# A change to a kernel

A Trainium2 kernel in Tile for eight cores. Each change is traced through the code before it is run; then its result is given, and at the end why.

## The inputs

From the reference program:

~~~python
kernel_name = 'mk_prb_d2_jaxref_r8_cb4391'
~~~

The reference program's inputs, by name, type and shape, before any split over the cores:

~~~text
L0_attn_x: bfloat16 [2, 1024, 128]
L0_attn_ln_w: bfloat16 [128]
L0_attn_ln_b: bfloat16 [128]
L0_attn_qkv_w: bfloat16 [384, 128]
L0_attn_qkv_b: bfloat16 [384]
L0_attn_out_w: bfloat16 [128, 128]
L0_attn_out_b: bfloat16 [128]
L0_ffn_gate_w: bfloat16 [128, 64]
L0_ffn_gate_b: bfloat16 [64]
L0_ffn_w1: bfloat16 [64, 128, 512]
L0_ffn_b1: bfloat16 [64, 512]
L0_ffn_w2: bfloat16 [64, 512, 128]
L0_ffn_b2: bfloat16 [64, 128]
L1_attn_W_rvk: bfloat16 [384, 128]
L1_attn_W_out: bfloat16 [128, 128]
L1_attn_time_decay: bfloat16 [128]
L1_attn_time_first: bfloat16 [128]
L1_ffn_Wg: bfloat16 [128, 8]
L1_ffn_W1: bfloat16 [8, 128, 256]
L1_ffn_b1: bfloat16 [8, 256]
L1_ffn_W2: bfloat16 [8, 256, 128]
L1_ffn_b2: bfloat16 [8, 128]
~~~

## The kernel

This version passes the check below. Parts that the changes do not touch are left out, as marked.

~~~python
import numpy as np
import ml_dtypes
import concourse.bass as bass
from concourse import mybir
F32 = mybir.dt.float32
BF = mybir.dt.bfloat16
I32 = mybir.dt.int32
AF = mybir.ActivationFunctionType
OP = mybir.AluOpType
AX = mybir.AxisListType
GROUPS = [list(range(8))]
LN2 = 0.6931471805599453
def input_shard_spec():
    e8 = ("core_a", "core_b", "hbm")
    return {
        "L0_ffn_w1": (e8, None, None),
        "L0_ffn_b1": (e8, None),
        "L0_ffn_w2": (e8, None, None),
        "L0_ffn_b2": (e8, None),
    }
def _consts():
    r = np.arange(128)
    ident = np.eye(128)
    us = (r[:, None] < r[None, :]).astype(np.float32)
    ones = np.ones((128, 128))
# ... lines 26 to 57 left out
def kernel(tc, ins, outs):
# ... lines 59 to 61 left out
    V, S, G, T = nc.vector, nc.scalar, nc.gpsimd, nc.tensor
    cb_np, cf_np, c8_np, ct_np, io_np, wt_np = _consts()
    d_cb = nc.inline_tensor(cb_np, "k_cb")
    scr = nc.dram_tensor("k_scr", [128, 2048], BF)
# ... lines 66 to 70 left out
    with tc.sbuf_pool(name="sb", bufs=1) as sb, \
# ... lines 72 to 76 left out
        def st(shape, dt, name):
            return sb.tile(shape, dt, name=name)
        def ps1(shape=(128, 512), dt=F32):
            return pM.tile(list(shape), dt, name="m", tag="m")
        cols = [0.0]
        def MM(o, lhsT, rhs, **kw):
            n = 1
            for d in rhs.shape[1:]:
                n *= d
            cols[0] += n * lhsT.shape[0] / 128.0
            T.matmul(o, lhsT=lhsT, rhs=rhs, **kw)
        def ps2():
            return pS.tile([128, 1024], F32, name="S", tag="S")
# ... lines 90 to 155 left out
        ident = cb[:, 0:128]
        blk8 = cb[:, 128:256]
        us = cb[:, 256:384]
        ones = cb[:, 384:512]
# ... lines 160 to 168 left out
        def keep(o):
            MM(o[:, 0:256], lhsT=zw[:, 0:1].to_broadcast([128, 128]), rhs=ident[:, 0:1].to_broadcast([128, 256]), start=False, stop=False, skip_group_check=True)
        v32 = st([128, 8, 16, 32], BF, "v32")
        V.memset(v32[:], 0.0)
        V.memset(v32[:, :, :, 8:9], 1.0)
        def warm(n):
            t = ps1()
            for _ in range(n):
                T.matmul(t[:], lhsT=zw[:, 0:1].to_broadcast([128, 128]), rhs=zw[:, 0:1].to_broadcast([128, 512]), start=True, stop=True, skip_group_check=True)
        def stats(x_ap, n, name):
# ... lines 179 to 190 left out
            return mean, v
        def rstd(v, n, name, scale=1.0 / 128, eps=0):
            t = st([128, n], F32, name + "l")
            r = st([128, n], F32, name + "r")
            S.activation(t[:], v[:], AF.Ln, bias=epsc[:, eps:eps + 1], scale=scale)
            S.activation(r[:], t[:], AF.Exp, scale=-0.5)
            return r
        man = tc.manual_schedule(engines={mybir.EngineType.PE, mybir.EngineType.Activation, mybir.EngineType.DVE})
        man.__enter__()
        warm(5)
        pw = ps1([128, 1024], BF)
        for a in range(3):
            T.transpose(pw[:, a * 128:(a + 1) * 128], qw[:, a, :], ident)
        wqT = st([128, 3, 128], BF, "wqT")
        S.copy(wqT[:].rearrange("p a b -> p (a b)"), pw[:, 0:384])
        lnwf = st([128, 2], F32, "lnwf")
        V.tensor_copy(lnwf[:], lnw[:])
        slot = list(range(8)) + list(range(10, 18))
# ... lines 209 to 216 left out
        def bn10(lo, hi):
            for i in range(lo, hi):
                V.bn_stats(s6a[:, i, :], xs[:, (i + 8) % 10, :])
        def stats10(lo, hi):
            z = slice(lo, hi)
            V.tensor_tensor(ad[:, z], s6a[:, z, 1], s6a[:, z, 4], op=OP.subtract)
            V.tensor_tensor(av[:, z], s6a[:, z, 2], s6a[:, z, 5], op=OP.add)
            V.scalar_tensor_tensor(ad[:, z], ad[:, z], 32.0, ad[:, z], op0=OP.mult, op1=OP.mult)
            V.tensor_tensor(av[:, z], av[:, z], ad[:, z], op=OP.add)
            V.tensor_tensor(am[:, z], s6a[:, z, 1], s6a[:, z, 4], op=OP.add)
            V.tensor_scalar(am[:, z], am[:, z], 0.5, None, op0=OP.mult)
        def rs10(lo, hi):
            z = slice(lo, hi)
            S.activation(al[:, z], av[:, z], AF.Ln, bias=epsc[:, 1:2], scale=(1 + 1e-5) / 128)
            S.activation(ar[:, z], al[:, z], AF.Exp, scale=-0.5)
        s6b = st([128, 8, 6], F32, "s6b")
        sm2 = st([128, 8], F32, "sm2")
        sv2 = st([128, 8], F32, "sv2")
        sd2 = st([128, 8], F32, "sd2")
        rl = st([128, 8], F32, "rl")
        r1b = st([128, 8], F32, "r1b")
        def bn8(lo, hi):
            for i in range(lo, hi):
                V.bn_stats(s6b[:, i, :], xs[:, 10 + i, :])
        def stats8():
            V.tensor_tensor(sd2[:], s6b[:, :, 1], s6b[:, :, 4], op=OP.subtract)
            V.tensor_tensor(sv2[:], s6b[:, :, 2], s6b[:, :, 5], op=OP.add)
            V.scalar_tensor_tensor(sd2[:], sd2[:], 32.0, sd2[:], op0=OP.mult, op1=OP.mult)
            V.tensor_tensor(sv2[:], sv2[:], sd2[:], op=OP.add)
            V.tensor_tensor(sm2[:], s6b[:, :, 1], s6b[:, :, 4], op=OP.add)
            V.tensor_scalar(sm2[:], sm2[:], 0.5, None, op0=OP.mult)
        xn2 = st([128, 10, 128], BF, "xn2")
        hT = st([128, 1280], BF, "hT")
        def h_t(lo, n, act):
            pt = pO.tile([128, 1024], BF, name="hq", tag="O") if n == 2 and lo >= 6 else ps1([128, 1024], BF)
            for i in range(n):
                T.transpose(pt[:, i * 128:(i + 1) * 128], xn2[:, lo + i, :], ident)
            if act:
                S.activation(hT[:, lo * 128:(lo + n) * 128], pt[:, 0:n * 128], AF.Identity, bias=lnwf[:, 1:2], scale=lnwf[:, 0:1])
            else:
                V.tensor_scalar(hT[:, lo * 128:(lo + n) * 128], pt[:, 0:n * 128], lnwf[:, 0:1], lnwf[:, 1:2], op0=OP.mult, op1=OP.add)
        def qk_bias(w, n, two):
            if two:
                t = ps2()
                u, ss = t[:, 0:n], t[:, 512:512 + n]
            elif n == 256:
                t = ps1()
                u, ss = t[:, 0:n], t[:, 256:256 + n]
            else:
                u, ss = ps1()[:], ps1()[:]
            T.matmul(u, lhsT=qbr[:, w * 128:(w + 1) * 128], rhs=ones[:, 0:1].to_broadcast([128, n]), start=True, stop=False)
            return u, ss
        def qk_norm(dst, w, src, n, name, uss):
            u, ss = uss
            T.matmul(u, lhsT=wqT[:, w, :], rhs=src, start=False, stop=True)
            yield
            sq = st([128, n], BF, name + "sq")
            S.activation(sq[:], u, AF.Square)
            yield
            T.matmul(ss, lhsT=blk8, rhs=sq[:], start=True, stop=True)
            lg = st([128, n], F32, name + "lg")
            S.activation(lg[:], ss, AF.Ln, scale=65536.0)
            rn = st([128, n], F32, name + "rn")
            S.activation(rn[:], lg[:], AF.Exp, scale=-0.5, bias=epsc[:, 2:3])
            V.scalar_tensor_tensor(dst, rn[:], 1e12, u, op0=OP.min, op1=OP.mult)
            yield
        qT = st([128, 256], BF, "qT")
        kT = st([128, 1024], BF, "kT")
# ... lines 285 to 288 left out
        def logits(i0):
            pl = lps[i0] = ps1()
            for i in range(4):
                MM(pl[:, i * 72:(i + 1) * 72], lhsT=xT[:, i0 + i, :], rhs=gch[:], start=True, stop=False)
                MM(pl[:, i * 72:(i + 1) * 72], lhsT=xT[:, i0 + i, :], rhs=gcl[:], start=False, stop=True)
        def lgraw(i0):
            S.copy(lgt[:, i0:i0 + 4, :].rearrange("p i e -> p (i e)"), lps[i0][:, 0:288])
        def r_all():
            S.activation(al[:], av[:], AF.Ln, bias=epsc[:, 0:1], scale=1.0 / 128)
            S.activation(r1[:], al[:], AF.Exp, scale=-0.5)
        def x_mm(k):
            pt = ps1([128, 1024], BF)
            for i in range(8):
                T.transpose(pt[:, i * 128:(i + 1) * 128], xs[:, slot[8 * k + i], :], ident)
            return pt
        def x_cp(pt, k, q, n):
            S.copy(xT[:, 8 * k + q:8 * k + q + n, :].rearrange("p a b -> p (a b)"), pt[:, q * 128:(q + n) * 128])
        def v_proj(k):
            pv = ps1()
            for i in range(4):
                T.matmul(pv[:, i * 128:(i + 1) * 128], lhsT=hT[:, (4 * k + i) * 128:(4 * k + i + 1) * 128], rhs=wqT[:, 2, :], start=True, stop=True)
            V.tensor_copy(v32[:, 4 * k:4 * k + 4, :, 0:8], pv[:].rearrange("p (i h d) -> p i h d", i=4, d=8))
        fz = [pO.tile([128, 512], F32, name="fz", tag="O")]
        def fill(n):
            for _ in range(n):
                T.matmul(fz[0][:, 0:128], lhsT=zw[:, 0:1].to_broadcast([128, 128]), rhs=zw[:, 0:1].to_broadcast([128, 128]), start=True, stop=True, skip_group_check=True)
# ... lines 315 to 321 left out
        bk = qk_bias(1, 256, True)
        pg = ps1()
        T.matmul(pg[:, 0:72], lhsT=ones, rhs=gw[:], start=True, stop=True)
        gc = st([128, 72], F32, "gc")
        gch = st([128, 72], BF, "gch")
        gcl = st([128, 72], BF, "gcl")
        def xn2_v(p):
            i = (p + 8) % 10
            V.tensor_scalar(xn2[:, i, :], xs[:, i, :], am[:, p:p + 1], ar[:, p:p + 1], op0=OP.subtract, op1=OP.mult)
        V.scalar_tensor_tensor(gc[:], pg[:, 0:72], -1.0 / 128, gw[:], op0=OP.mult, op1=OP.add)
        V.tensor_copy(gch[:], gc[:])
        V.tensor_tensor(gcl[:], gc[:], gch[:], op=OP.subtract)
        bn10(4, 6)
        for p in range(4):
            xn2_v(p)
        p1 = x_mm(1)
        x_cp(p1, 1, 0, 4)
        fill(3)
        logits(0)
        fill(2)
        h_t(8, 2, True)
        bn10(6, 8)
        h_t(0, 2, False)
        lgraw(0)
        x_cp(p1, 1, 4, 4)
        fz[0] = pO.tile([128, 512], F32, name="fz", tag="O")
        fill(2)
        gq = qk_norm(qT[:], 0, hT[:, 1024:1280], 256, "q", bq)
        gk = qk_norm(kT[:, 0:256], 1, hT[:, 0:256], 256, "k0", bk)
        next(gq)
        next(gk)
        next(gq)
        next(gk)
        bn10(8, 10)
        stats10(4, 10)
        logits(4)
        logits(8)
        fill(3)
        bn8(0, 2)
        rs10(4, 10)
        lgraw(4)
        for p in range(4, 8):
            xn2_v(p)
        next(gq)
        for v in range(4):
            V.tensor_scalar(qm[:, :, v, :], qT[:].rearrange("p (h t) -> p h t", h=2), cf[:, 12 + v:13 + v], 0.0, op0=OP.mult, op1=OP.add)
        for v in range(4, 8):
            G.tensor_scalar(qm[:, :, v, :], qT[:].rearrange("p (h t) -> p h t", h=2), cf[:, 12 + v:13 + v], 0.0, op0=OP.mult, op1=OP.add)
        next(gk)
        h_t(2, 4, False)
        kb = qk_bias(1, 512, False)
        lgraw(8)
        r_all()
        bn8(2, 4)
        fill(4)
        def second_keys():
            g = qk_norm(kT[:, 256:768], 1, hT[:, 256:768], 512, "k1", kb)
            next(g)
            for p in (8, 9):
                xn2_v(p)
            h_t(6, 2, False)
            v_proj(0)
            bn8(4, 8)
            yield
            next(g)
            v_proj(1)
            stats8()
            logits(12)
            yield
            next(g)
            lgraw(12)
            route_a()
            yield
            S.activation(rl[:], sv2[:], AF.Ln, bias=epsc[:, 0:1], scale=1.0 / 128)
            S.activation(r1b[:], rl[:], AF.Exp, scale=-0.5)
            g = qk_norm(kT[:, 768:1024], 1, hT[:, 768:1024], 256, "k2", qk_bias(1, 256, False))
            next(g)
            next(g)
            route_b()
            yield
            next(steps)
            next(g)
            for i in range(16):
                G.tensor_scalar(xn[:, i, :], xs[:, slot[i], :], sr[:, i:i + 1], nmr[:, i:i + 1], op0=OP.mult, op1=OP.add)
            S.activation(wd[:], tdf[:, 0:1], AF.Exp)
            G.tensor_scalar(wd[:], wd[:], -1.0, 0.0, op0=OP.mult, op1=OP.add)
            G.tensor_copy(uf[:], tdf[:, 1:2])
            yield
        sr = st([128, 16], F32, "sr")
        nmr = st([128, 16], F32, "nmr")
        xn = st([128, 16, 128], BF, "xn")
        gbf = st([128, 72], F32, "gbf")
        wT = st([128, 5, 128], BF, "wT")
        owT, roT = wT[:, 0, :], wT[:, 4, :]
        obF = st([128, 128], F32, "obF")
        base = st([128, 2, 128], F32, "base")
        wd = st([128, 1], F32, "wd")
        uf = st([128, 1], F32, "uf")
        tw = st([128, 256], F32, "tw")
        wB = st([128, 256], F32, "wB")
        def scale_max(E, i0, r_):
            E.tensor_tensor(lgt[:, i0:i0 + 8, :], lgt[:, i0:i0 + 8, :], r_.unsqueeze(2).to_broadcast([128, 8, 72]), op=OP.mult)
            E.tensor_tensor(lgt[:, i0:i0 + 8, :], lgt[:, i0:i0 + 8, :], gbf[:].unsqueeze(1).to_broadcast([128, 8, 72]), op=OP.add)
            for i in range(i0, i0 + 8):
                V.max(t8[:, i, :], lgt[:, i, 0:64])
        def route_a():
            G.tensor_copy(gbf[:], gbb[:])
            G.tensor_copy(sr[:, 0:8], r1[:, 2:10])
            scale_max(G, 0, sr[:, 0:8])
        def route_b():
            G.tensor_copy(sr[:, 8:16], r1b[:])
            scale_max(V, 8, r1b[:])
            G.tensor_tensor(nmr[:, 0:8], am[:, 2:10], r1[:, 2:10], op=OP.mult)
            G.tensor_tensor(nmr[:, 8:16], sm2[:], r1b[:], op=OP.mult)
            for z in (slice(0, 8), slice(8, 16)):
                G.tensor_scalar(nmr[:, z], nmr[:, z], -1.0, 0.0, op0=OP.mult, op1=OP.add)
            G.memset(b1[:], 0.0)
            nc.sync.dma_start(out=b1[0:8, :], in_=ins["L0_ffn_b1"][:, :])
            G.memset(b2[:], 0.0)
            nc.sync.dma_start(out=b2[0:8, :], in_=ins["L0_ffn_b2"][:, :])
# ... lines 442 to 445 left out
        def consts2():
            pw2 = ps1([128, 1024], BF)
            T.transpose(pw2[:, 0:128], ow[:], ident)
            for a in range(3):
                T.transpose(pw2[:, (1 + a) * 128:(2 + a) * 128], rw[:, a, :], ident)
            T.transpose(pw2[:, 512:640], row[:], ident)
            V.tensor_copy(wT[:].rearrange("p a b -> p (a b)"), pw2[:, 0:640])
            yield
            po = ps1()
            T.matmul(po[:, 0:128], lhsT=qb[:, 0:1].to_broadcast([128, 128]), rhs=owT, start=True, stop=True)
            V.tensor_tensor(obF[:], po[:, 0:128], obb[:], op=OP.add)
            for h in range(2):
                V.tensor_scalar(base[:, h, :], xs[:, 8 + h, :], am[:, h:h + 1], r1[:, h:h + 1], op0=OP.subtract, op1=OP.mult)
            V.tensor_tensor(base[:], base[:], xs[:, 8:10, :], op=OP.add)
            V.tensor_tensor(base[:], base[:], obF[:].unsqueeze(1).to_broadcast([128, 2, 128]), op=OP.add)
            V.tensor_scalar(tw[:], cf[:, 20:276], wd[:, 0:1], None, op0=OP.mult)
            V.tensor_scalar(wB[:], cf[:, 20:276], 0.0, wd[:, 0:1], op0=OP.mult, op1=OP.add)
        rcv = st([128, 8, 256], BF, "rcv")
        def moe():
            mk = st([128, 16, 8], BF, "mk")
            V.tensor_tensor(mk[:], lgt[:, :, 64:72], t8[:, :, 2:3].to_broadcast([128, 16, 8]), op=OP.is_ge)
            eg = st([128, 16, 11], F32, "eg")
            G.tensor_tensor(eg[:, :, 0:8], lgt[:, :, 64:72], t8[:, :, 0:1].to_broadcast([128, 16, 8]), op=OP.subtract)
            G.tensor_tensor(eg[:, :, 8:11], t8[:, :, 0:3], t8[:, :, 0:1].to_broadcast([128, 16, 3]), op=OP.subtract)
            yield 0
            mkp = mk[:].rearrange("p (k j) e -> p k j e", j=2)
            pt_ = ps1()
            MM(pt_[:, 0:128], lhsT=mk[:].rearrange("p i e -> p (i e)"), rhs=ones, start=True, stop=True)
            totB = st([128, 128], BF, "totB")
            V.tensor_copy(totB[:], pt_[:, 0:128])
            pp = ps1()
            pp4 = pp[:, 0:128].rearrange("p (k j e) -> p k j e", j=2, e=8)
            for j in range(2):
                MM(pp4, lhsT=us, rhs=mkp[:, :, j:j + 1, :].to_broadcast([128, 8, 2, 8]), start=(j == 0), stop=False, skip_group_check=True)
            MM(pp4[:, :, 1, :], lhsT=ident, rhs=mkp[:, :, 0, :], start=False, stop=False, skip_group_check=True)
            yield 0
            MM(pp[:, 0:128], lhsT=totB[:], rhs=wt[:], start=False, stop=True, skip_group_check=True)
            posm = st([128, 2, 8, 8], BF, "posm")
            for j in range(2):
# ... lines 485 to 488 left out
            P = st([128, 2, 8, 64, 8], BF, "P")
            it3 = iota_c[:].rearrange("p (c e) -> p c e", e=8)
            def pbuild(eng, j, k0, n):
                eng.tensor_tensor(P[:, j, k0:k0 + n, :, :], posm[:, j, k0:k0 + n, :].unsqueeze(2).to_broadcast([128, n, 64, 8]),
                                  it3.unsqueeze(1).to_broadcast([128, n, 64, 8]), op=OP.is_equal)
            pbuild(V, 0, 0, 2)
            pbuild(V, 1, 0, 2)
            ppt = ps1([128, 1024], BF)
            for j in range(2):
                T.transpose(ppt[0:64, j * 128:(j + 1) * 128], posx[:, j, :, :].rearrange("p e k -> p (e k)"), ident)
            posT = st([64, 128, 2], BF, "posT")
            V.tensor_copy(posT[:].rearrange("q p j -> q j p"), ppt[0:64, 0:256].rearrange("q (j p) -> q j p", j=2))
            nc.sync.dma_start(out=scr[:, :].rearrange("(c e) (k t) -> (e k) c t", e=8, k=8),
                              in_=posT[:].rearrange("q p j -> q (p j)").unsqueeze(1).to_broadcast([64, 16, 256]))
            PB = st([128, 8, 256], BF, "PB")
            for hb in range(2):
                src0 = bat * 4 if hb == 0 else (1 - bat) * 4
                nc.sync.dma_start(out=PB[:, 4 * hb:4 * hb + 4, :].rearrange("p k t -> p (k t)"), in_=scr[:, bass.ds(src0 * 256, 1024)])
            for k0, n in ((2, 3), (5, 3)):
                for j in range(2):
                    pbuild(V, j, k0, n)
            yield 0
            c2 = consts2()
            pb = ps1()
            order = [(k, j) for k in range(8) for j in range(2)]
            for i, (k, j) in enumerate(order):
                MM(pb[:], lhsT=xn[:, 2 * k + j, :], rhs=P[:, j, k, :, :].rearrange("p c e -> p (c e)"), start=(i == 0), stop=(i == 15))
                if i == 7:
                    S.activation(eg[:], eg[:], AF.Exp)
                    gd = st([128, 16], F32, "gd")
                    V.tensor_reduce(gd[:], eg[:, :, 8:11], axis=AX.X, op=OP.add)
# ... lines 520 to 524 left out
                if i in (9, 11, 13):
                    next(c2, None)
                if i % 2 == 1:
                    yield 0
            bufT = st([128, 64, 8], BF, "bufT")
            V.tensor_copy(bufT[:].rearrange("p c e -> p (c e)"), pb[:])
            PT = st([128, 4, 2048], BF, "PT")
            for s in range(4):
                V.tensor_scalar(PT[:, s, :], PB[:].rearrange("p k t -> p (k t)"), cf[:, s:s + 1], None, op0=OP.is_equal)
            yield 0
            hTs = st([128, 4, 64, 8], BF, "hTs")
            phs = []
            def ffn1(ht):
                ph = ps1()
                MM(ph[:], lhsT=b1[:, ht::4], rhs=ind_e, start=True, stop=False, skip_group_check=True)
                for e in range(8):
                    MM(ph[:, e::8], lhsT=w1[:, e, ht::4], rhs=bufT[:, :, e], start=False, stop=(e == 7), skip_group_check=True)
                phs.append(ph)
            def gelu(ht):
                S.activation(hTs[:, ht, :, :].rearrange("p c e -> p (c e)"), phs[ht][:], AF.Gelu)
            for ht in range(3):
                ffn1(ht)
                yield 0
            for ht in range(3):
                gelu(ht)
            pgs = ps2()
            for s in range(4):
                for i, (k, j) in enumerate(order):
                    MM(pgs[:, s * 8:(s + 1) * 8], lhsT=P[:, j, k, s * 16:(s + 1) * 16, :].rearrange("p c e -> p (c e)"),
                             rhs=gt[:, 2 * k + j, :], start=(i == 0), stop=(i == 15))
            gsm = st([128, 4, 8], F32, "gsm")
# ... lines 556 to 561 left out
            for _ in range(2):
                keep(obuf[max(obuf)])
            py = ps1()
            MM(py[:], lhsT=b2[:], rhs=ind_e, start=True, stop=False, skip_group_check=True)
            for ht in range(4):
                for e in range(8):
                    MM(py[:, e::8], lhsT=w2[:, e, ht, :], rhs=hTs[:, ht, :, e], start=False, stop=(e == 7 and ht == 3), skip_group_check=True)
            yT = st([128, 512], BF, "yT")
            V.tensor_copy(yT[:], py[:])
            yield 0
            pyt = ps1([128, 1024], BF)
            for s in range(4):
                T.transpose(pyt[:, s * 128:(s + 1) * 128], yT[:, s * 128:(s + 1) * 128], ident)
            y = st([128, 4, 128], BF, "y")
            for s in range(4):
                V.tensor_scalar(y[:, s, :], pyt[:, s * 128:(s + 1) * 128], gsl[:, s:s + 1], None, op0=OP.mult)
            yield 0
            snd = st([128, 8, 256], BF, "snd")
            for k in range(4):
                pc = ps1()
                for i in range(4):
                    ti = 4 * k + i
                    for s in range(4):
                        MM(pc[:, i * 128:(i + 1) * 128], lhsT=PT[:, s, (ti // 2) * 256 + ti % 2:(ti // 2) * 256 + 256:2],
                                 rhs=y[:, s, :], start=(s == 0), stop=(s == 3))
                    if i % 2 == 1:
                        yield 0
                V.tensor_copy(snd[:, 2 * k:2 * k + 2, :].rearrange("p c f -> p (c f)"), pc[:])
            with tc.collective(replica_groups=GROUPS, shared_outs=[rcv[:]], sems=1) as cc:
                (sem,) = cc.sems
                n = cc.remote_dma_broadcast_einops(rcv[:], snd[:], remote_sem=sem, rearrange="R p S f -> S p R f")
                cc.wait_inc(sem, n, acquire=[rcv[:]])
        Pf = st([128, 257], F32, "Pf")
        Af = st([128, 257], F32, "Af")
        Bf = st([128, 257], F32, "Bf")
        G.memset(Pf[:, 0:1], -1.0e38)
        G.memset(Af[:, 0:1], 0.0)
        G.memset(Bf[:, 0:1], 0.0)
        M0 = st([128, 256], F32, "M0")
        N0 = st([128, 256], F32, "N0")
        D0 = st([128, 256], F32, "D0")
        SG = st([128, 256], F32, "SG")
        MR = st([128, 256], F32, "MR")
        x1m = st([128, 2, 128], F32, "x1m")
        xb = st([128, 2, 128], F32, "xb")
        def finish_attention(half):
            oh = wk.tile([128, 512], BF, name="oh")
            ol = wk.tile([128, 512], BF, name="ol")
            if half == 0:
                of = st([128, 512], F32, "of")
                S.copy(of[:], obuf[0][:])
                yield
                G.tensor_copy(oh[:], of[:])
                G.tensor_tensor(ol[:], of[:], oh[:], op=OP.subtract)
            else:
                V.tensor_copy(oh[:], obuf[1][:])
                V.tensor_tensor(ol[:], obuf[1][:], oh[:], op=OP.subtract)
            yield
            pq = ps1()
            for g in range(4):
                MM(pq[:, g * 128:(g + 1) * 128], lhsT=oh[:, g * 128:(g + 1) * 128], rhs=ident, start=True, stop=False)
                MM(pq[:, g * 128:(g + 1) * 128], lhsT=ol[:, g * 128:(g + 1) * 128], rhs=ident, start=False, stop=True)
            O3 = pq[:].rearrange("p (h d) -> p h d", d=32)
            rd = wk.tile([128, 16], F32, name="rd")
            V.reciprocal(rd[:], O3[:, :, 8])
            on = wk.tile([128, 128], BF, name="on")
            V.tensor_tensor(on[:].rearrange("p (h d) -> p h d", d=8), O3[:, :, 0:8], rd[:].unsqueeze(2).to_broadcast([128, 16, 8]), op=OP.mult)
            ok = wk.tile([128, 16], F32, name="ok")
            V.tensor_scalar(ok[:], O3[:, :, 8], 1e-20, None, op0=OP.is_ge)
            V.scalar_tensor_tensor(ok[:], O3[:, :, 8], 1e20, ok[:], op0=OP.is_le, op1=OP.mult)
            V.tensor_reduce(okc[:, half:half + 1], ok[:], axis=AX.X, op=OP.add)
            yield
            project(on, half)
            yield
        def project(on, half):
            pt = ps1([128, 1024], BF)
            T.transpose(pt[:, 0:128], on[:], ident)
            onT = wk.tile([128, 128], BF, name="onT")
            V.tensor_copy(onT[:], pt[:, 0:128])
            px = ps1()
            MM(px[:, 0:128], lhsT=onT[:], rhs=owT, start=True, stop=True)
            V.tensor_tensor(xb[:, half, :], px[:, 0:128], base[:, half, :], op=OP.add)
        okc = st([128, 2], F32, "okc")
        def true_max_attention():
            onA = [xn2[:, h, :] for h in range(2)]
            with tc.For_i(0, 8) as v:
                for half in range(2):
                    qd = xn2[:, 2 + half, :]
                    V.tensor_copy(qd, qm[:, half, bass.ds(v, 1), :].rearrange("p o t -> p (o t)"))
                    for gi in range(2):
                        s_ = ps2()
                        for c in range(2):
                            T.matmul(s_[:, c * 512:(c + 1) * 512], lhsT=qd[64 * gi:64 * gi + 64, :],
                                     rhs=kT[64 * gi:64 * gi + 64, c * 512:(c + 1) * 512], start=True, stop=True)
                        mx = wk.tile([128, 1], F32, name="mx")
                        V.tensor_reduce(mx[:], s_[:], axis=AX.X, op=OP.max)
                        V.tensor_scalar(mx[:], mx[:], -float(8 ** 0.5), None, op0=OP.mult)
                        ex = ep.tile([128, 1024], BF, name="E", tag="E")
                        S.activation(ex[:], s_[:], AF.Exp, bias=mx[:, 0:1], scale=float(8 ** 0.5))
                        pt = ps1([128, 1024], BF)
                        for j in range(8):
                            T.transpose(pt[:, j * 128:(j + 1) * 128], ex[:, j * 128:(j + 1) * 128], ident)
                        eT = ep.tile([128, 1024], BF, name="ET", tag="E")
                        V.tensor_copy(eT[:], pt[:])
                        po = ps1()
                        for j in range(8):
                            T.matmul(po[:, 0:9], lhsT=eT[:, j * 128:(j + 1) * 128],
                                     rhs=v32[:, j, bass.ds(v + 8 * gi, 1), 0:9].rearrange("p o d -> p (o d)"), start=(j == 0), stop=(j == 7))
                        rz = wk.tile([128, 1], F32, name="rz")
                        V.reciprocal(rz[:], po[:, 8:9])
                        V.tensor_scalar(onA[half][:, bass.ds(v * 8 + 64 * gi, 8)], po[:, 0:8], rz[:, 0:1], None, op0=OP.mult)
            for half in range(2):
                project(onA[half], half)
        units = [(half, 2 * jj + j, gp) for half in range(2) for jj in range(4) for gp in range(2) for j in range(2)]
        stile, etile = {}, {}
        def a_s(u):
            half, j, gp = units[u]
            s_ = ps2()
            for gi in range(2):
                MM(s_[:, gi * 512:(gi + 1) * 512], lhsT=kT[64 * gi:64 * gi + 64, j * 128:(j + 1) * 128],
                   rhs=qm[64 * gi:64 * gi + 64, half, 4 * gp:4 * gp + 4, :].rearrange("p v t -> p (v t)"), start=True, stop=True)
            stile[u] = s_
        def a_exp(u):
            e_ = ep.tile([128, 2, 4, 128], BF, name="E", tag="E")
            S.activation(e_[:].rearrange("p g v t -> p (g v t)"), stile[u][:], AF.Exp, scale=float(8 ** 0.5))
            etile[u] = e_
        def a_pv(u):
            half, j, gp = units[u]
            if u % 16 == 0:
                obuf[half] = pO.tile([128, 512], F32, name="O", tag="O")
            for gi in range(2):
                g = 2 * gi + gp
                cols[0] += 128
                for v in range(4):
                    T.matmul(obuf[half][32 * v:32 * v + 32, g * 128:(g + 1) * 128], lhsT=v32[:, j, 4 * g + v, :], rhs=etile[u][:, gi, v, :],
                        start=(j == 0 and g == 0), stop=(j == 7), skip_group_check=True)
        obuf = {}
        steps = moe()
        sk = second_keys()
        fin0 = finish_attention(0)
        hold, live = 0, True
        a_s(0)
        for u in range(32):
            cols[0] = 0.0
            a_exp(u)
            if u < 31:
                a_s(u + 1)
            next(sk, None)
            if u == 18:
                a_pv(16)
            if u > 0 and u != 17:
                a_pv(u - 1)
            if u < 6:
                pass
            elif live and hold == 0:
                try:
                    hold = next(steps)
                except StopIteration:
                    live = False
            else:
                hold = max(0, hold - 1)
            if u in (17, 18, 24, 26, 27):
                next(fin0, None)
            if u > 0 and u != 17:
                while cols[0] < (1100 if u < 6 else 1050):
                    keep(obuf[max(obuf)])
        a_pv(31)
        for _ in steps:
            pass
        for _ in finish_attention(1):
            pass
        okb = st([128, 1], BF, "okb")
        V.tensor_tensor(okb[:], okc[:, 0:1], okc[:, 1:2], op=OP.add)
        pk_ = ps1()
        T.matmul(pk_[0:1, 0:1], lhsT=okb[:], rhs=ones[:, 0:1], start=True, stop=True)
        oki = st([1, 1], I32, "oki")
        V.tensor_copy(oki[:], pk_[0:1, 0:1])
        warm(3)
        man.__exit__(None, None, None)
        n_ok = nc.values_load(oki[0:1, 0:1], min_val=0, max_val=4096)
        with tc.If(n_ok < 4096):
            true_max_attention()
        man2 = tc.manual_schedule(engines={mybir.EngineType.PE, mybir.EngineType.Activation, mybir.EngineType.DVE})
        man2.__enter__()
        px = ps1()
        for r in range(8):
            T.matmul(px[:, 0:256], lhsT=ident, rhs=rcv[:, r, :], start=(r == 0), stop=(r == 7))
        x1 = st([128, 2, 128], F32, "x1")
        V.tensor_tensor(x1[:].rearrange("p h d -> p (h d)"), px[:, 0:256], xb[:].rearrange("p h d -> p (h d)"), op=OP.add)
        mv = st([128, 2, 2], F32, "mv")
        s6 = st([128, 2, 6], F32, "s6")
        for h in range(2):
            V.bn_stats(s6[:, h, :], x1[:, h, :])
        for h in range(2):
            V.bn_aggr(mv[:, h, :], s6[:, h, :])
        rs = st([128, 2], F32, "rs")
        S.activation(rs[:], mv[:, :, 1], AF.Ln, bias=epsc[:, 0:1])
        S.activation(rs[:], rs[:], AF.Exp, scale=-0.5)
        xh = st([128, 2, 128], BF, "xh")
        xw = st([128, 2, 128], F32, "xw")
        nm = st([128, 2], F32, "nm")
        for h in range(2):
            V.tensor_scalar(xh[:, h, :], x1[:, h, :], mv[:, h, 0:1], rs[:, h:h + 1], op0=OP.subtract, op1=OP.mult)
        V.scalar_tensor_tensor(nm[:], mv[:, :, 0], -1.0, rs[:], op0=OP.mult, op1=OP.mult)
        warm(4)
        pt = ps1([128, 1024], BF)
        for h in range(2):
            T.transpose(pt[:, h * 128:(h + 1) * 128], xh[:, h, :], ident)
        xnT = st([128, 256], BF, "xnT")
        V.tensor_copy(xnT[:].rearrange("c (p h) -> c h p", h=2), pt[:, 0:256].rearrange("c (h p) -> c h p", h=2))
        for h in range(2):
            G.tensor_scalar(xw[:, h, :], x1[:, h, :], rs[:, h:h + 1], nm[:, h:h + 1], op0=OP.mult, op1=OP.add)
        xl = st([128, 2, 128], BF, "xl")
        G.tensor_tensor(xl[:], xw[:], xh[:], op=OP.subtract)
        kvr = ps2()
        k_, v_, r_ = kvr[:, 0:256], kvr[:, 512:768], kvr[:, 768:1024]
        T.matmul(k_, lhsT=wT[:, 3, :], rhs=xnT[:], start=True, stop=True)
        T.matmul(r_, lhsT=wT[:, 1, :], rhs=xnT[:], start=True, stop=True)
        T.matmul(v_, lhsT=wT[:, 2, :], rhs=xnT[:], start=True, stop=True)
        hm = st([128, 2, 8, 256], BF, "hm")
        pzs = []
        def zmm(i):
            q, t = i // 2, i % 2
            pz = ps1()
            T.matmul(pz[:], lhsT=mb1[:, t::2], rhs=sel8.rearrange("k (e t) -> k e t", e=8)[:, 2 * q:2 * q + 2, 0:1].to_broadcast([128, 2, 256]), start=True, stop=False, skip_group_check=True)
            for e in range(2):
                T.matmul(pz[:, e * 256:(e + 1) * 256], lhsT=m1[:, 2 * q + e, t::2], rhs=xnT[:], start=False, stop=(e == 1), skip_group_check=True)
            pzs.append(pz)
        def zrelu(i, dve=False):
            q, t = i // 2, i % 2
            dst = hm[:, t, 2 * q:2 * q + 2, :].rearrange("p e t -> p (e t)")
            if dve:
                V.tensor_scalar(dst, pzs[i][:], 0.0, None, op0=OP.max)
            else:
                S.activation(dst, pzs[i][:], AF.Relu)
        ea = st([128, 4, 256], F32, "ea")
# ... lines 798 to 802 left out
        S.activation(sa[:], r_, AF.Abs)
        S.activation(SG[:], sa[:], AF.Exp, scale=-1.0)
        for i in range(3):
            zmm(i)
        zrelu(0)
        zrelu(1)
        G.tensor_copy(cs[:, 0:1], Pf[:, 256:257])
        V.tensor_tensor(ea[:, 1, :], k_, Pf[:, 1:257], op=OP.subtract)
        S.activation(ee[:, 1, :], ea[:, 1, :], AF.Exp)
        V.scalar_tensor_tensor(ea[:, 0, :], Pf[:, 0:256], wd[:, 0:1], Pf[:, 1:257], op0=OP.add, op1=OP.subtract)
        S.activation(ee[:, 0, :], ea[:, 0, :], AF.Exp)
        V.scalar_tensor_tensor(M0[:], k_, uf[:, 0:1], Pf[:, 0:256], op0=OP.add, op1=OP.max)
        zmm(3)
# ... lines 816 to 821 left out
        with tc.collective(replica_groups=GROUPS, shared_outs=[ca[:]], sems=1) as cc:
            (sem,) = cc.sems
            n = cc.remote_dma_broadcast_einops(ca[:], cs[:], remote_sem=sem, repeat="R p f -> S p R f")
            cc.wait_inc(sem, n, acquire=[ca[:]])
        V.scalar_tensor_tensor(ea[:, 3, :], k_, uf[:, 0:1], M0[:], op0=OP.add, op1=OP.subtract)
        G.tensor_tensor(ea[:, 2, :], Pf[:, 0:256], M0[:], op=OP.subtract)
        TM = st([128, 256], F32, "TM")
        G.tensor_tensor(TM[:], tw[:], M0[:], op=OP.subtract)
        ptl = pO.tile([128, 1024], BF, name="ptl", tag="O")
        for h in range(2):
            T.transpose(ptl[:, h * 128:(h + 1) * 128], xl[:, h, :], ident)
        xlT = st([128, 256], BF, "xlT")
        zrelu(2)
# ... lines 835 to 838 left out
        plg = pO.tile([128, 512], F32, name="plg", tag="O")
        for h in range(2):
            T.matmul(plg[:, 8 * h:8 * h + 8], lhsT=xnT[:, h::2], rhs=wg[:], start=True, stop=False)
            T.matmul(plg[:, 8 * h:8 * h + 8], lhsT=xlT[:, 128 * h:128 * h + 128], rhs=wg[:], start=False, stop=True)
        lg = st([128, 2, 8], F32, "lg")
        g8 = st([128, 2, 8], F32, "g8")
        ge = st([128, 2, 8], F32, "ge")
        gs = st([128, 2], F32, "gs")
        gk = st([128, 2, 8], F32, "gk")
        S.activation(ee[:, 3, :], ea[:, 3, :], AF.Exp)
        V.tensor_copy(lg[:].rearrange("p h e -> p (h e)"), plg[:, 0:16])
        for h in range(2):
            V.max(g8[:, h, :], lg[:, h, :])
        V.tensor_tensor(ge[:], lg[:], g8[:, :, 0:1].to_broadcast([128, 2, 8]), op=OP.subtract)
        S.activation(ge[:], ge[:], AF.Exp)
        S.activation(ee[:, 2, :], ea[:, 2, :], AF.Exp)
        zrelu(4)
        zmm(6)
        S.activation(SG[:], SG[:], AF.Ln, bias=epsc[:, 3:4])
        V.tensor_tensor(gk[:], lg[:], g8[:, :, 1:2].to_broadcast([128, 2, 8]), op=OP.is_ge)
        V.tensor_tensor(ev[:, 1, :], ee[:, 3, :], v_, op=OP.mult)
        V.tensor_reduce(gs[:], ge[:], axis=AX.X, op=OP.add)
        V.reciprocal(gs[:], gs[:])
        V.tensor_tensor(gk[:], gk[:], gs[:].unsqueeze(2).to_broadcast([128, 2, 8]), op=OP.mult)
        V.tensor_tensor(ge[:], ge[:], gk[:], op=OP.mult)
        G.tensor_tensor(D0[:], ee[:, 2, :], Bf[:, 0:256], op=OP.mult)
# ... lines 865 to 869 left out
        def second(q, h):
            pm = ps1()
            T.matmul(pm[:], lhsT=ones, rhs=mb2[:, q * 512:(q + 1) * 512], start=True, stop=False, skip_group_check=True)
            for e in range(4):
                for t in range(2):
                    T.matmul(pm[:, e * 128:(e + 1) * 128], lhsT=hm[:, t, 4 * q + e, h::2], rhs=m2[:, 4 * q + e, t, :],
                             start=False, stop=(e == 3 and t == 1), skip_group_check=True)
            pms[q, h] = pm
        pms, prods = {}, {}
        def acc(q, h):
            pr = st([128, 4, 128], BF, "pr%d%d" % (q, h))
            V.tensor_tensor(pr[:], pms[q, h][:].rearrange("p (e d) -> p e d", d=128),
                            ge[:, h, 4 * q:4 * q + 4].unsqueeze(2).to_broadcast([128, 4, 128]), op=OP.mult)
            prods[q, h] = pr
        def summ(q, h):
            for e in range(4):
                T.matmul(pf[:, h * 512:h * 512 + 128], lhsT=ident, rhs=prods[q, h][:, e, :], start=(q == 0 and e == 0), stop=False)
        pf = ps2()
        second(0, 0)
# ... lines 889 to 896 left out
        V.tensor_scalar(fa[:], TM[:], cp[:, 0:1], 60.0, op0=OP.add, op1=OP.min)
        V.tensor_scalar(cl[:], cl[:], cp[:, 0:1], None, op0=OP.subtract)
        fe = st([128, 256], F32, "fe")
        S.activation(fe[:], fa[:], AF.Exp)
        S.activation(cl[:], cl[:], AF.Exp)
        V.scalar_tensor_tensor(MR[:], r_, 0.0, SG[:], op0=OP.min, op1=OP.subtract)
        zrelu(6)
        second(0, 1)
# ... lines 905 to 909 left out
        V.scalar_tensor_tensor(D0[:], fe[:], cab[:, 1:2], D0[:], op0=OP.mult, op1=OP.add)
        S.activation(D0[:], D0[:], AF.Ln)
        V.scalar_tensor_tensor(N0[:], fe[:], cab[:, 0:1], N0[:], op0=OP.mult, op1=OP.add)
        acc(0, 0)
        second(1, 0)
        V.tensor_tensor(D0[:], MR[:], D0[:], op=OP.subtract)
        S.activation(D0[:], D0[:], AF.Exp)
        acc(0, 1)
        second(1, 1)
# ... lines 919 to 927 left out
        for h in range(2):
            T.matmul(pf[:, h * 512:h * 512 + 128], lhsT=yw[:, h::2], rhs=roT, start=False, stop=True)
        V.tensor_tensor(x2[:].rearrange("p (h d) -> p h d", h=2), pf[:].rearrange("p (h d) -> p h d", h=2)[:, :, 0:128], x1[:], op=OP.add)
        man2.__exit__(None, None, None)
# ... lines 932 to 938 left out
~~~

## The check

Each version is built for the chip and then run in the instruction-level simulator with its race detector on. The run must end, and the outputs must be finite and agree with the reference within bounds. A version can fail by a data race, a semaphore race, a deadlock, NaN or inf, wrong values, a read of memory that it has not written, or a refusal by the build. The simulator fills memory that was never written with NaN and refuses most reads of bytes that still belong to an earlier tile. Tile gives a tile its slot at its first write; tiles of one tag take their slots in the order in which the code first writes them, while other ready work may be reordered; a deadlock over slots is found when the kernel is built.

## Change 1, to the kernel above

~~~diff
--- before.py
+++ after.py
@@ -377,6 +377,7 @@
         def second_keys():
             g = qk_norm(kT[:, 256:768], 1, hT[:, 256:768], 512, "k1", kb)
             next(g)
+            next(g)
             for p in (8, 9):
                 xn2_v(p)
             h_t(6, 2, False)
@@ -384,16 +385,15 @@
             bn8(4, 8)
             yield
             next(g)
+            stats8()
+            yield
             v_proj(1)
-            stats8()
             logits(12)
-            yield
-            next(g)
-            lgraw(12)
-            route_a()
-            yield
             S.activation(rl[:], sv2[:], AF.Ln, bias=epsc[:, 0:1], scale=1.0 / 128)
             S.activation(r1b[:], rl[:], AF.Exp, scale=-0.5)
+            route_a()
+            yield
+            lgraw(12)
             g = qk_norm(kT[:, 768:1024], 1, hT[:, 768:1024], 256, "k2", qk_bias(1, 256, False))
             next(g)
             next(g)
@@ -604,6 +604,16 @@
         MR = st([128, 256], F32, "MR")
         x1m = st([128, 2, 128], F32, "x1m")
         xb = st([128, 2, 128], F32, "xb")
+        def tposes(pq, oh, ol, gs):
+            for g in gs:
+                MM(pq[:, g * 128:(g + 1) * 128], lhsT=oh[:, g * 128:(g + 1) * 128], rhs=ident, start=True, stop=False)
+                MM(pq[:, g * 128:(g + 1) * 128], lhsT=ol[:, g * 128:(g + 1) * 128], rhs=ident, start=False, stop=True)
+        rsum = []
+        def sum_received():
+            px = pO.tile([128, 512], F32, name="px", tag="O")
+            for r in range(8):
+                T.matmul(px[:, 0:256], lhsT=ident, rhs=rcv[:, r, :], start=(r == 0), stop=(r == 7))
+            rsum.append(px)
         def finish_attention(half):
             oh = wk.tile([128, 512], BF, name="oh")
             ol = wk.tile([128, 512], BF, name="ol")
@@ -613,14 +623,22 @@
                 yield
                 G.tensor_copy(oh[:], of[:])
                 G.tensor_tensor(ol[:], of[:], oh[:], op=OP.subtract)
+                yield
+                pq = ps1()
+                tposes(pq, oh, ol, range(4))
             else:
-                V.tensor_copy(oh[:], obuf[1][:])
-                V.tensor_tensor(ol[:], obuf[1][:], oh[:], op=OP.subtract)
-            yield
-            pq = ps1()
-            for g in range(4):
-                MM(pq[:, g * 128:(g + 1) * 128], lhsT=oh[:, g * 128:(g + 1) * 128], rhs=ident, start=True, stop=False)
-                MM(pq[:, g * 128:(g + 1) * 128], lhsT=ol[:, g * 128:(g + 1) * 128], rhs=ident, start=False, stop=True)
+                def grp(t, gp):
+                    return t[:].rearrange("p (a b t) -> p a b t", a=2, b=2)[:, :, gp, :]
+                V.tensor_copy(grp(oh, 0), grp(obuf[1], 0))
+                V.tensor_tensor(grp(ol, 0), grp(obuf[1], 0), grp(oh, 0), op=OP.subtract)
+                yield
+                pq = ps1()
+                tposes(pq, oh, ol, (0, 2))
+                yield
+                V.tensor_copy(grp(oh, 1), grp(obuf[1], 1))
+                V.tensor_tensor(grp(ol, 1), grp(obuf[1], 1), grp(oh, 1), op=OP.subtract)
+                tposes(pq, oh, ol, (1, 3))
+                sum_received()
             O3 = pq[:].rearrange("p (h d) -> p h d", d=32)
             rd = wk.tile([128, 16], F32, name="rd")
             V.reciprocal(rd[:], O3[:, :, 8])
@@ -631,11 +649,23 @@
             V.scalar_tensor_tensor(ok[:], O3[:, :, 8], 1e20, ok[:], op0=OP.is_le, op1=OP.mult)
             V.tensor_reduce(okc[:, half:half + 1], ok[:], axis=AX.X, op=OP.add)
             yield
-            project(on, half)
-            yield
-        def project(on, half):
+            if half:
+                V.tensor_tensor(okb[:], okc[:, 0:1], okc[:, 1:2], op=OP.add)
+                project(on, half, ok_count)
+            else:
+                project(on, half)
+            yield
+        okb = st([128, 1], BF, "okb")
+        oki = st([1, 1], I32, "oki")
+        def ok_count():
+            pk_ = ps1()
+            T.matmul(pk_[0:1, 0:1], lhsT=okb[:], rhs=ones[:, 0:1], start=True, stop=True)
+            V.tensor_copy(oki[:], pk_[0:1, 0:1])
+        def project(on, half, between=None):
             pt = ps1([128, 1024], BF)
             T.transpose(pt[:, 0:128], on[:], ident)
+            if between:
+                between()
             onT = wk.tile([128, 128], BF, name="onT")
             V.tensor_copy(onT[:], pt[:, 0:128])
             px = ps1()
@@ -697,6 +727,7 @@
                         start=(j == 0 and g == 0), stop=(j == 7), skip_group_check=True)
         obuf = {}
         steps = moe()
+        fin1 = finish_attention(1)
         sk = second_keys()
         fin0 = finish_attention(0)
         hold, live = 0, True
@@ -711,7 +742,7 @@
                 a_pv(16)
             if u > 0 and u != 17:
                 a_pv(u - 1)
-            if u < 6:
+            if u < 7:
                 pass
             elif live and hold == 0:
                 try:
@@ -722,30 +753,26 @@
                 hold = max(0, hold - 1)
             if u in (17, 18, 24, 26, 27):
                 next(fin0, None)
+            if u == 31:
+                for _ in steps:
+                    pass
+                next(fin1)
             if u > 0 and u != 17:
                 while cols[0] < (1100 if u < 6 else 1050):
                     keep(obuf[max(obuf)])
+        next(fin1)
         a_pv(31)
         for _ in steps:
             pass
-        for _ in finish_attention(1):
+        for _ in fin1:
             pass
-        okb = st([128, 1], BF, "okb")
-        V.tensor_tensor(okb[:], okc[:, 0:1], okc[:, 1:2], op=OP.add)
-        pk_ = ps1()
-        T.matmul(pk_[0:1, 0:1], lhsT=okb[:], rhs=ones[:, 0:1], start=True, stop=True)
-        oki = st([1, 1], I32, "oki")
-        V.tensor_copy(oki[:], pk_[0:1, 0:1])
-        warm(3)
         man.__exit__(None, None, None)
         n_ok = nc.values_load(oki[0:1, 0:1], min_val=0, max_val=4096)
         with tc.If(n_ok < 4096):
             true_max_attention()
         man2 = tc.manual_schedule(engines={mybir.EngineType.PE, mybir.EngineType.Activation, mybir.EngineType.DVE})
         man2.__enter__()
-        px = ps1()
-        for r in range(8):
-            T.matmul(px[:, 0:256], lhsT=ident, rhs=rcv[:, r, :], start=(r == 0), stop=(r == 7))
+        px = rsum[0]
         x1 = st([128, 2, 128], F32, "x1")
         V.tensor_tensor(x1[:].rearrange("p h d -> p (h d)"), px[:, 0:256], xb[:].rearrange("p h d -> p (h d)"), op=OP.add)
         mv = st([128, 2, 2], F32, "mv")
~~~

### Trace

1. Hunks in order.
   - `second_keys`: an extra `next(g)` for k1 on the first trip. `stats8()` and `v_proj(1)` swap places across a yield. The `rl`/`r1b` activations and `route_a()` move to the third trip, and `lgraw(12)` to the fourth. Touches PSUM tags m and O, `kT`, `lgt`, `sv2`.
   - `tposes` and `sum_received` are new. The second takes a tag O tile and reads `rcv`.
   - `finish_attention`: half 1 is split into groups gp=0 and gp=1 of `obuf[1]`, with `pq`, `oh`, `ol`.
   - `ok_count` (its matmul and the `oki` copy) moves into `project`, through `between`; the `okb` addition now stands in `finish_attention`, before `project`.
   - `fin1` is created early. `steps` starts at u=7. At u=31 `steps` is drained and `next(fin1)` runs; another `next(fin1)` precedes `a_pv(31)`.
   - The old `px` loop and `warm(3)` go, and `px = rsum[0]`.

2. `second_keys`, trip u=0. The k1 generator does `T.matmul(u, ...)`, then `S.activation(sq[:], u, AF.Square)`. Its source `hT[:, 256:768]` is from `h_t(2, 4, False)`, issued earlier. On Activation, Square follows `a_exp(0)`, whose `a_s(0)` precedes it on PE. Nothing waits backwards.
   Trip u=1: the blk8 matmul, Ln, Exp and the write of `kT[:, 256:768]`, then `stats8()`. `bn8(4, 8)` came at u=0, so `s6b` is full.
   First reader of j=2 is unit 4, issued by `a_s(4)` at u=3. The write at u=1 is earlier than the old one at u=2.

3. Trip u=2: `v_proj(1)`, `logits(12)`, `rl` from `sv2` (written at u=1), then `route_a()`. Does `route_a` need `lgraw(12)`? It calls `scale_max(G, 0, ...)`, so only `lgt` rows 0 to 7, filled by `lgraw(0)` and `lgraw(4)` before the loop. Rows 12 to 15 are first scaled by `scale_max(V, 8, r1b[:])` in `route_b` at u=3, after `lgraw(12)` at the head of that trip. `v32` rows 4 to 7 are first read for unit 8 in `a_pv(8)` at u=9. All produced in time.

4. Tag m slots here. The pool sizes are on left-out lines. Old peak: `u`, `pl` of `logits(12)`, and `ss` held together. New: at u=1 `u` and `ss`, `ss` freed by the Ln and `u` by the `scalar_tensor_tensor`; at u=2 `pv`, then `pl`; at u=3 `lgraw(12)` frees `pl` before the k2 tile is written. At u=0 `u` and `pv` are held, as before. The peak falls, so no new slot cycle arises.
   The trip count of `second_keys` stays at five, with `next(steps)` still at u=4 after `route_b`.

5. `u < 7` delays `moe` by one trip. Part of `moe` is left out, so exact trips are approximate: second step u=7, `pb` u=9 to 16, `bufT` about u=17, `ffn1(0..2)` u=18 to 20, gelus u=21. Three `ph` tiles may sit in tag m at u=18 to 20; does `fin0` ask for m then? Its trips 17 and 18 are the copy and the G split, with no PSUM tile. `pq` comes at u=24, `project` at u=26. By then at most a `pc` is held beside them, and its copy on DVE needs only its own matmuls; `px` needs `onT`, whose copy frees `pt`.
   The `keep(obuf[max(obuf)])` in `moe` falls after u=18, when `obuf[1]` exists. `base` and `owT` come from `consts2` around u=13 to 15, ahead of u=26.

6. Does `fin0` keep its phase? Half 0 now yields after the copy, after the G pair, after the statistics and after `project`: four yields, as before. Calls at 17, 18, 24, 26, 27 match, with `None` as default at the end.

7. u=31: is `obuf[1]` complete for gp=0 when it is read? For half 1, jj=3 gives units 28 (j6, gp0), 29 (j7, gp0), 30 (j6, gp1), 31 (j7, gp1). `a_pv(u - 1)` at u=31 is unit 30 and precedes `next(fin1)`. Units 28 and 29 were issued at u=29 and u=30. `grp(t, gp)` splits 512 into (a=2, b=2, 128) and takes b=gp, which are columns of g=0,2 or 1,3; this agrees with `g = 2 * gi + gp`. The gp=0 values are final.

8. Afterwards `keep` may still write `o[:, 0:256]`, which covers g=0. It multiplies `zw` with `start=False`, the same zero filler that already runs before the reads in the passing kernel. So the sums already copied are unaffected, and Tile orders its write behind the DVE reads of that bank. `a_pv(31)` writes g=1,3 with `start` false, so no has_written bit is cleared; it follows `tposes(pq, oh, ol, (0, 2))` on PE, which itself needs both DVE results. The Trainium skill's PSUM page makes two engines on one bank and quadrant a collision even at disjoint columns; both pairs touch the same tile, so Tile's same-bank tracking puts a wait between them.

9. Partial tiles: `oh` and `ol` have only groups 0,2 written when `tposes` reads g=0 and g=2. Groups 1,3 are written after `a_pv(31)` and then read. `ol` takes one PSUM input and one SBUF input, which is legal on DVE. In `pq`, a later g's `start=True` clears the bits of the bank but not its data, by the same page; g=0 and g=2 were finished, so nothing is overwritten. `O3` is read only after all four.

10. `sum_received` takes tag O. If that tag has one slot (the u=17 gap suggests it), `px` waits for `obuf[1]` to be released. Its last access is the DVE subtract of gp=1; no `keep` follows. That subtract waits on `a_pv(31)`, already ahead on PE, and on the DVE copy into `oh` just before it. No cycle.
   Who writes `rcv`? `moe` was drained at u=31, so `cc.wait_inc(sem, n, acquire=[rcv[:]])` stands in the code before the reading matmuls, and Tile orders them behind it. The sends need `snd`, all from PE and DVE work issued earlier, so no core holds its send behind its own wait.

11. `px` is held in tag O across `tc.If`. `true_max_attention` takes tags m, S and E only, and `project(onA[half], half)` has `between=None`. Next tag O users are `ptl` and `plg`, after `x1` has read `px` on DVE. The sum uses fp32 PSUM over 256 columns, one group, eight terms as before.

12. `ok_count`: `okc[:, 0:1]` is from `fin0` at u=24 and `okc[:, 1:2]` precedes `okb` on DVE. `pt`, `pk_` and `px` use tag m. `pk_` can reuse `pq`, whose DVE readers come earlier; the DVE copies free `pk_` and `pt` before the final matmul. `okb`, `oki`, `okc` are bound before the generators run. `values_load` follows the `oki` write. Removing `warm(3)` takes away no consumer.

13. Weighing: no fault followed to the end. The riskiest new access is the early read of `obuf[1]` at u=31, closed by `a_pv(u - 1)` standing before it together with the unit order (gp=0 ends at unit 29). Second is the early read of `rcv`, closed by the acquire. Remaining doubt lies in the unseen pool sizes and `moe` lines. The version is expected to pass.

Verdict before the run: it passes the check (chance of passing: 86 in 100).

### Result

The version passed the check.

## Why change 1 passed

A near version deadlocked:

~~~text
concourse.bass_interp.DeadlockException: Deadlock detected!
Tile m_1396 (needed by I-1374, BassTileConditionalBlock from kernel.py::771) is waiting for a slot of tag 'm' (without tag= or offset=, a tile's tag is its name) of pool 'pM' (bufs=3); only 1 of that tag's slots is held (by m_1331), but this control-flow block can't start until as many are free as its body uses.
If the tiles on a line above must be live at the same time, raise bufs= for their tag or give some of them another tag.
Core 0, ins I-1530, InstTensorTensor from kernel.py::777 deadlocked waiting for instruction I-1519, InstTensorTensor from kernel.py::673 to complete in instruction I-1530
[cut]
~~~

From that version to this one:

~~~diff
--- before.py
+++ after.py
@@ -611,5 +611,5 @@
         rsum = []
         def sum_received():
-            px = ps1()
+            px = pO.tile([128, 512], F32, name="px", tag="O")
             for r in range(8):
                 T.matmul(px[:, 0:256], lhsT=ident, rhs=rcv[:, r, :], start=(r == 0), stop=(r == 7))
~~~

The easiest place to break was the received sum, which moved from after `tc.If(n_ok < 4096)` to before it. Its tile `px` is written by `sum_received`, but last read by the `x1` addition after the block, so its slot is held across the whole conditional.

The near version drew it with `px = ps1()`, tag m of pool `pM`. Its message says `bufs=3`, one slot held by `m_1331` (likely this `px`), and states the deciding rule: the block "can't start until as many are free as its body uses". The body draws tag m through its `pt`, `po` and `project`, so two free slots were evidently too few.

The release of `px` waits for the `x1` addition. That addition also reads `xb`, which `project` writes inside the block as well. I-1530 waiting for I-1519, both InstTensorTensor, is likely that pair. The block waits for the slot, the slot for the addition, and the addition for the block.

`px = pO.tile([128, 512], F32, name="px", tag="O")` removes the first link: nothing in `true_max_attention` or `project` draws from `pO`, so holding `px` cannot delay the block. Tag O's next users, `ptl` and `plg`, come after the `x1` addition.

Build-time deadlocks yield no program; the version's behaviour on a chip is not run.

The trace in hindsight. The forecast was right. Step 11 decided it: `px` is held across `tc.If` in a tag the body never takes. It did not state the rule on free slots.

Step 11 is false in "takes tags m, S and E only": the body also takes `mx`, `rz` and `onT` from `wk`, tags by name; none is in `pO`. Step 1 is false in "`steps` starts at u=7": `next(steps)` in `second_keys` first advances it at u=4, as step 4 says. Step 1 is also false in that `route_a()` moves to the third trip: it stood on the third trip of `second_keys` before the change too, and only the `rl` and `r1b` activations came there from the fourth. Step 13 ranked the reads of `obuf[1]` and `rcv` highest; the near run points to the `px` slot.

Step 5's later trips and its lone `pc`, step 8's zero `zw` and step 10's one-slot tag O rest on left-out lines. The pass settles that no slot cycle was found; the message adds `bufs=3` for `pM`.

To carry over. When a change moves a tile's first write before a `tc.If` while its last read stays after it, check that the tile's tag leaves as many slots free as the block's body uses, or that the body does not use that tag.
